# A change to a kernel

A Trainium2 kernel in raw Bass. Each change is traced through the code before it is run; then its result is given, and at the end why.

## The inputs

The reference program's inputs, by name, type and shape:

~~~text
L0_attn_a_x: float32 [4, 1024, 128]
L0_attn_a_Wk: float32 [128, 128]
L0_attn_a_Wq: float32 [128, 128]
L0_attn_a_Wv: float32 [128, 128]
L0_attn_a_Wo: float32 [128, 128]
L0_attn_a_bo: float32 [128]
L0_attn_a_kln_w: float32 [8]
L0_attn_a_kln_b: float32 [8]
L0_attn_a_qln_w: float32 [8]
L0_attn_a_qln_b: float32 [8]
L0_attn_b_ternary_factor_u: float32 [1024, 128]
L0_attn_b_ternary_factor_v: float32 [1024, 128]
L0_ffn_ln1_g: float32 [128]
L0_ffn_ln1_b: float32 [128]
L0_ffn_attn_w: float32 [128, 128]
L0_ffn_ln2_g: float32 [128]
L0_ffn_ln2_b: float32 [128]
L0_ffn_gate_w: float32 [8, 128]
L0_ffn_gate_proj: float32 [8, 512, 128]
L0_ffn_up_proj: float32 [8, 512, 128]
L0_ffn_down_proj: float32 [8, 128, 512]
~~~

## The kernel

This version passes the check below. Parts that the changes do not touch are left out, as marked.

~~~python
from contextlib import ExitStack
import concourse.bass as bass
from concourse import mybir
F32 = mybir.dt.float32
F32R = mybir.dt.float32r
BF16 = mybir.dt.bfloat16
U32 = mybir.dt.uint32
I32 = mybir.dt.int32
ALU = mybir.AluOpType
ACT = mybir.ActivationFunctionType
AX = mybir.AxisListType
P = 128
BATCH, SEQ, DIM = 4, 1024, 128
TILES = SEQ // P
ALL = BATCH * TILES
HALF = 512
EPS = 1e-5
HEADS, HD = 16, 8
GROUP = 4
GROUPS = HEADS // GROUP
STACK = P // GROUP
MASKED = -1e30
CH, RANK = 16, 64
MSG_SCALE = 0.03125
EXPERTS, INTER = 8, 512
BLOCKS = INTER // P
UNITS = EXPERTS * BLOCKS
GTOK = 4
TOP = 2
# ... lines 30 to 38 left out
ROW = DIM + 2
DUMP = TOP * ALL * P
# ... lines 41 to 49 left out
    def __init__(self, eng, sem, base=0):
        self.eng, self.sem, self.base, self.n = eng, sem, base, 0
# ... lines 52 to 55 left out
def row_moments(dve, link, stats, mean, spread, work, tiles, spread_twice=None):
# ... lines 57 to 76 left out
    both = k["x_dev"][:, plain.start:twice.stop]
# ... lines 78 to 80 left out
    both = slice(plain.start, twice.stop)
# ... lines 82 to 98 left out
def setup_phase(nc, d, k):
    with ExitStack() as ctx, ExitStack() as phase:
# ... lines 101 to 103 left out
        def sem(name):
            sems.append(ctx.enter_context(nc.semaphore(name)))
            return sems[-1]
# ... lines 107 to 120 left out
        head_sums = sb("head_sums", [P, 2 * HEADS])
# ... lines 122 to 261 left out
def attention_phase(nc, d, k):
    RINGS = 6
    HALVES_OF = 2
# ... lines 265 to 272 left out
    COLS = GTOK * DIM
    STEPS = ((0, 3), (3, 6), (6, 9), (9, 12), (12, 14), (14, 16))
    STEP_TILES = 3
    HEAD_STAGES, EARLY_UNITS = 5, 12
    with ExitStack() as ctx, ExitStack() as phase:
# ... lines 278 to 280 left out
        def sem(name):
            sems.append(ctx.enter_context(nc.semaphore(name)))
            return sems[-1]
        stats, mean, spread, work, dev, rstd, z = (k[n] for n in ("a_stats", "a_mean", "a_spread", "a_work", "a_dev", "a_rstd", "a_z"))
        zT = sb("a_zT", [P, SEQ])
# ... lines 286 to 497 left out
        def _(sp):
# ... lines 499 to 506 left out
            def spread(u, g, made):
# ... lines 508 to 510 left out
                for h in range(GROUP):
                    rows = head_rows(h)
# ... lines 513 to 542 left out
        def _(pe):
# ... lines 544 to 630 left out
            def count(u):
# ... lines 632 to 638 left out
            def group(u, b, g, prev, prep, follows, shifted, high=None):
                G, nb = GROUPS * b + g, (b + 1 if g == GROUPS - 1 else b)
                ahead, last_of_prev = (g + 1) % GROUPS, u.n
                score_made, stacks, z_made, normed, turned, shifted_high = {}, [], [], [], [], high
# ... lines 643 to 707 left out
            turned = [turn_tokens(u, n, normed[n]) for n in range(HALVES_OF)]
# ... lines 709 to 711 left out
        def _(act):
# ... lines 713 to 754 left out
            def head_turned_rows(u, i):
                src, cols = u.next(), slice(0, (STEPS[i][1] - STEPS[i][0]) * P)
# ... lines 757 to 834 left out
        def _(pool):
# ... lines 836 to 838 left out
            def affine(nb, a, heads=slice(0, HEADS)):
                one = qk[:, :, a, heads, :]
                rows = [P, TILES, heads.stop - heads.start, HD]
# ... lines 842 to 950 left out
        def _(dve):
# ... lines 952 to 977 left out
            def first_group(u, link):
                heads = slice(0, GROUP)
                rows = [P, TILES, GROUP, HD]
# ... lines 981 to 1067 left out
            def head_sums(u, i):
                t0, t1 = STEPS[i]
                own = early[:, t0:t1, 0:DIM]
                product = u.next()[:, 0:(t1 - t0) * HEAD_COLS].rearrange("p (t e) -> p t e", e=HEAD_COLS)
                u.wait_full(dve)
                dve.wait_ge(plain_done, (t1 - 1) // GTOK + 1)
                dve.tensor_tensor(own, own, product[:, :, 0:DIM], ALU.add).then_inc(head_taken, 1)
                dve.tensor_copy(raw_logits[:, t0:t1, :], product[:, :, DIM:]).then_inc(u.free(), 1)
                dve.wait_ge(head_taken, i + 1)
                for t in range(t0, t1):
                    ins = dve.bn_stats(flat_stats[:, t * 6:(t + 1) * 6], early[:, t, 0:DIM])
                ins.then_inc(head_stats, 1)
                return u.n
# ... lines 1081 to 1112 left out
            def take_counts(u):
                src = u.next()
                u.wait_full(dve)
                for i, to in enumerate((earlier_rows, tile_counts)):
                    dve.tensor_copy(to, src[:, i * ROUTE:(i + 1) * ROUTE].rearrange("p (t e) -> p t e", e=EXPERTS))
                dve.tensor_copy(k["numbers"][:, :], src[:, 2 * ROUTE:2 * ROUTE + NB]).then_inc(u.free(), 1)
                u.wait_emptied(dve, u.n)
# ... lines 1120 to 1267 left out
def moe_phase(nc, d, k, name, first_time, out_dram=None):
    GROUPS_ALL = ALL // GTOK
    HALF_GROUPS = GROUPS_ALL // HALVES
    COLS = GTOK * DIM
    DOWNS = EXPERTS
    CHUNKS = 3 * EXPERTS
    RAWS = 12
    FACTOR_PARTS = CH * DIM // HALF
    HALF_TILES = ALL // HALVES
# ... lines 1277 to 1279 left out
    PAIRS = GTOK // 2
# ... lines 1281 to 1283 left out
    with ExitStack() as ctx, ExitStack() as phase:
# ... lines 1285 to 1287 left out
        def sem(n):
            sems.append(ctx.enter_context(nc.semaphore(f"{name}_{n}")))
            return sems[-1]
# ... lines 1291 to 1297 left out
        rows = [k["rows0"], sb("rows1", [P, HALF_TILES, ROW])]
# ... lines 1299 to 1318 left out
        w_hi, w_lo = ([sb(f"w_{part}{i}", [P, UNITS * P], F32R) for i in range(2)] for part in ("hi", "lo"))
# ... lines 1320 to 1364 left out
        PIECE = UNITS * P // PIECES
# ... lines 1366 to 1368 left out
        factors = staged[:, :].rearrange("p (c z) -> p c z", z=DIM)
# ... lines 1370 to 1377 left out
        def groups(a):
# ... lines 1379 to 1383 left out
        def landing(a, g):
            side, at = (h, g) if not a else (flat_rows[g // 2], g % 2)
            return side[:, at * TOP * COLS:(at + 1) * TOP * COLS]
        @block.sync
        def _(sp):
            if not first_time:
                for i, w in enumerate(prepared):
                    for n in range(PIECES):
                        cols = slice(n * PIECE, (n + 1) * PIECE)
# ... lines 1393 to 1404 left out
            def keep_weights(piece):
                i, n = divmod(piece, KEPT)
                cols = slice(n * HALF, (n + 1) * HALF)
                sp.dma_start(k["weights"][i][:, cols].bitcast(F32), prepared[i][:, cols].bitcast(F32)).then_inc(weights_kept, 16)
            def kept_by(n):
                return KEPT * len(prepared) * (n - UNROLL) // (NB - UNROLL)
            def bring_back(a):
# ... lines 1412 to 1414 left out
                rows = back_rows[0:DUMP, :].rearrange("(t p n) e -> p t n e", p=P, n=TOP)
                for g in range(HALF_GROUPS):
                    at = a * HALF_TILES + g * GTOK
                    sp.dma_start(landing(a, g).rearrange("p (t n e) -> p t n e", n=TOP, e=DIM),
                                 rows[:, at:at + GTOK, :, :]).then_inc(landed[a * HALF_GROUPS + g], 16)
            if first_time:
                for rows, src in ((slice(0, RANK), "u"), (slice(RANK, P), "v")):
                    sp.dma_start(factors[rows], d[src].rearrange("(c r) z -> r c z", r=RANK)).then_inc(factors_in, 16)
# ... lines 1423 to 1442 left out
            def store(g):
                rows = out_dram.rearrange("b (n p) e -> p (b n) e", p=P)
                x = k["x"][:, :].rearrange("p (n e) -> p n e", e=DIM)
                sp.wait_ge(token_done, GTOK * (g + 1))
                sp.dma_start(rows[:, g * GTOK:(g + 1) * GTOK, :], x[:, g * GTOK:(g + 1) * GTOK, :]).then_inc(out_stored, 16)
# ... lines 1448 to 1456 left out
        def _(pe):
            def turn_weight(c):
# ... lines 1459 to 1463 left out
                turned = raw[c % RAWS].rearrange("p (q n) -> p n q" if chunk(c)[1] == 2 else "p (n q) -> p n q", n=BLOCKS)
# ... lines 1465 to 1467 left out
            def head(a):
# ... lines 1469 to 1478 left out
                for i, g in enumerate(mine):
# ... lines 1480 to 1483 left out
                    for j in range(PAIRS):
                        if q:
                            pe.wait_ge(product_free, PAIRS * (q - 1) + j + 1)
                        for t in range(2):
                            at = (2 * j + t) * P
# ... lines 1489 to 1493 left out
            def count(a):
# ... lines 1495 to 1499 left out
            if first_time:
# ... lines 1501 to 1503 left out
                for i in range(FACTOR_PARTS):
# ... lines 1505 to 1508 left out
                    for j in range(HALF // DIM):
                        at = i * HALF + j * DIM
# ... lines 1511 to 1524 left out
            def products(to, w, e, i):
                cols = ds(e * INTER, INTER)
# ... lines 1527 to 1578 left out
        def _(act):
            def normalise(g):
# ... lines 1581 to 1584 left out
                for t in range(GTOK):
                    at = g * GTOK + t
# ... lines 1587 to 1589 left out
            def keep_rows(a):
                act.wait_ge(second_scaled, a)
                for g in groups(a):
                    for t in range(GTOK):
                        at, mine = g * GTOK + t, g * GTOK + t - a * HALF_TILES
# ... lines 1595 to 1597 left out
            def weight_high(c):
                _, mat, cols = chunk(c)
                act.wait_ge(weight_full, c + 1)
                if mat == 2:
                    act.copy(w_down[:, cols], out[c % 2][:, :]).then_inc(down_taken, 1)
                else:
                    act.copy(w_hi[mat][:, cols], out[c % 2][:, :]).then_inc(weight_hi, 1)
# ... lines 1605 to 1637 left out
            def high_rows(b):
# ... lines 1639 to 1641 left out
                act.copy(t_hi[b % TURNS][:, :], t32[b % TURNS][:, :]).then_inc(t_hi_ready, 1)
            def copy_turned(b):
# ... lines 1644 to 1647 left out
                act.copy(innerT[p][:, :], inner_turn[p][:, :]).then_inc(innerT_ready[p], 1)
# ... lines 1649 to 1665 left out
        def _(pool):
# ... lines 1667 to 1674 left out
            def send(a, j):
                t, n = j // TOP, j % TOP
                to = row_of[:, n, a * HALF_TILES + t:a * HALF_TILES + t + 1]
                pool.indirect_dma_start(sent_rows[:, :], bass.IndirectOffsetOnAxis(ap=to, axis=0),
                                        rows[a][:, t, :], None).then_inc(sent[a], 16)
# ... lines 1680 to 1696 left out
            for g in groups(1):
                pool.wait_ge(added, PAIRS * (g - GROUPS_BEFORE + 1))
                cols = slice(g * COLS, (g + 1) * COLS)
                pool.tensor_tensor(k["x"][:, cols], k["x"][:, cols], h[:, cols], ALU.add).then_inc(x_summed, 1)
# ... lines 1701 to 1708 left out
        def _(dve):
# ... lines 1710 to 1720 left out
            def weight_low(c):
                e, mat, cols = chunk(c)
                dve.wait_ge(weight_hi, c + 1)
                dve.tensor_tensor(w_lo[mat][:, cols], out[c % 2][:, :], w_hi[mat][:, cols].bitcast(F32), ALU.subtract).then_inc(weight_free, 1)
            def head(a):
                for i, g in enumerate(groups(a)):
                    dve.wait_ge(late_y_done, i + 1)
                    for j in range(PAIRS):
                        mine = pair_tiles(g, j)
                        dve.wait_ge(product_full, PAIRS * (g - GROUPS_BEFORE) + j + 1)
# ... lines 1731 to 1734 left out
                    if i:
                        dve.wait_ge(added, PAIRS * (g - GROUPS_BEFORE))
# ... lines 1737 to 1739 left out
                dve.wait_ge(added, PAIRS * (g - GROUPS_BEFORE + 1))
# ... lines 1741 to 1745 left out
                dve.wait_ge(product_free, PAIRS * (g - GROUPS_BEFORE + 1))
# ... lines 1747 to 1785 left out
            def take_counts(a):
                dve.wait_ge(counts_full, a)
                dve.tensor_copy(kept_tallies[:, :, :, :].rearrange("p n t e -> p (n t e)"), tally[a][:, 0:2 * FLAT]).then_inc(counts_taken, 1)
                dve.wait_ge(counts_taken, 1)
# ... lines 1790 to 1962 left out
def message_phase(nc, k):
    PAIRS = TILES // 2
    SIDE = TILES // 2
    MOVES = 16
# ... lines 1967 to 1969 left out
    CHANNELS = BATCH * CH
    LATE = ALL // HALVES
# ... lines 1972 to 1975 left out
    COLS = GTOK * DIM
    ROUTED = BATCH // HALVES
    STEPS = ((0, 3), (3, 6), (6, 9), (9, 12), (12, 14), (14, 16))
    SCALED_AT, STEPS_FROM, SECOND_AT, KEPT_FROM = 2, 4, 11, 13
    COUNT_AT, SENT_FROM, SENDS_EACH = 2, 4, 3
    with ExitStack() as ctx, ExitStack() as phase:
# ... lines 1982 to 1984 left out
        def sem(n):
            sems.append(ctx.enter_context(nc.semaphore(f"m_{n}")))
            return sems[-1]
# ... lines 1988 to 1992 left out
        zT_hi, zT_lo = sb("zT_hi", [P, SEQ], F32R), sb("zT_lo", [P, SEQ], F32R)
        w_hi, w_lo = ([sb(f"{n}{i}", [P, P], F32R) for i in range(2)] for n in ("w_hi", "w_lo"))
# ... lines 1995 to 1997 left out
        tok = [sb(f"tok{i}", [P, 2, TILES, RANK]) for i in range(2)]
        sig = [[sb(f"sig{i}{s}", [P, SEQ]) for s in range(2)] for i in range(2)]
        turned = [sb(f"turned{g}", [P, 4, 4, 8, STACK]) for g in range(2)]
        sigT = [sb(f"sigT{g}", [P, 4, 4, 8, STACK]) for g in range(2)]
# ... lines 2002 to 2026 left out
        best, second, open_rows, half_blocks, firsts = (k[n] for n in ("best", "second", "open_rows", "half_blocks", "firsts"))
        f_ps = [ps(f"f_ps{s}", SEQ) for s in range(2)]
        v2_ps, v1_ps = ps("v2_ps", HALF), ps("v1_ps", HALF)
# ... lines 2030 to 2037 stand in the diff
            sem(n) for n in ("v2_taken", "v1_taken", "fin_w_ready", "fin_full", "msg_added", "msg_full", "x_added"))
        factors_swapped, v2_high, v1_high, fin_high = (
# ... lines 2040 to 2047 left out
            sem(n) for n in ("chosen_ready", "counts_full", "counts_taken", "places_ready"))
        landed = [sem(f"landed{i}") for i in range(2)]
        scattered = k["scattered", "f1"]
# ... lines 2051 to 2058 stand in the diff
        def permuted(tile, h):
            return tile.rearrange("p (s q a) -> p q s a", s=TILES, a=STACK)[:, 2 * h:2 * h + 2, :, :]
        def natural(tile):
            return tile.rearrange("p (q s a) -> p q s a", q=2, a=STACK)
# ... lines 2063 to 2077 left out
        def first(n):
            return isinstance(n, int) and n == 0
        def final(n):
            return isinstance(n, int) and n == CHANNELS - 1
        def at(c, number):
            return isinstance(c, int) and c == number
# ... lines 2084 to 2089 left out
        def sent_at(b, c, number):
            return b == ROUTED + 1 and at(c, number)
        @block.sync
        def _(sp):
            for to, of in ((slice(0, RANK), slice(RANK, P)), (slice(RANK, P), slice(0, RANK))):
                sp.dma_start(swapped_uv[to, :], k["uv"][of, :]).then_inc(factors_swapped, 16)
            def swap(m, p):
                sp.wait_ge(lo_ready, m + 1)
# ... lines 2098 to 2108 stand in the diff
                        sp.dma_start(sigT[1][j * STACK:(j + 1) * STACK, i, :, :, :],
                                     turned[1][i * STACK:(i + 1) * STACK, j, :, :, :]).then_inc(last_moved[a], 16)
            def bring_back(g):
                rows = k["back_rows"][0:DUMP, :].rearrange("(t p n) e -> p t n e", p=P, n=TOP)
                at = LATE + g * GTOK
                sp.dma_start(landing[g % 2][:, :, :, :], rows[:, at:at + GTOK, :, :]).then_inc(landed[g % 2], 16)
# ... lines 2115 to 2119 left out
            def body(b, c, n, p):
                if b == 0 and at(c, CH - 2):
                    sp.wait_ge(token_done, 2 * GTOK)
# ... lines 2123 to 2137 stand in the diff
            def turn_z(b):
                for i in range(2):
                    if b:
                        pe.wait_ge(msg_added, 2 * (b * CH - 3) + i + 1)
                    pe.wait_ge(z_ready, 2 * b + i + 1)
# ... lines 2143 to 2159 stand in the diff
                for j in range(STEPS[i][1] - STEPS[i][0]):
                    mm = pe.transpose(unit[0][:, j * P:(j + 1) * P], head_norm[:, j * DIM:(j + 1) * DIM], k["ident"][:, :])
                mm.then_inc(head_turned, 1)
            def head_products(n, i):
                pe.wait_ge(msg_added, 2 * (n - 2) + 2)
                pe.wait_ge(head_normT_ready, i + 1)
                for j in range(STEPS[i][1] - STEPS[i][0]):
                    mm = pe.matmul(unit[1][:, j * HEAD_COLS:(j + 1) * HEAD_COLS], head_normT[:, j * P:(j + 1) * P], k["head_w"][:, :],
                                   start=True, stop=True)
                mm.then_inc(head_product, 1)
            def count(n):
                pe.wait_ge(msg_added, 2 * (n - 2) + 2)
# ... lines 2172 to 2174 left out
                pe.matmul(unit[1][:, ROUTE:2 * ROUTE], k["ones"][:, :], flat, start=True, stop=True).then_inc(counts_full, 1)
            def by_token(m):
                pe.wait_ge(uv_taken, 2 * m + 2)
                for t in range(TILES):
                    for a in range(2):
                        rows = slice(a * RANK, (a + 1) * RANK)
                        to, part = unit[a][:, t * RANK:(t + 1) * RANK], tile_of(uv32[rows, :], t)
                        if t:
                            mm = pe.transpose(to, part, k["ident"][rows, rows])
                        else:
# ... lines 2185 to 2225 stand in the diff
                    for h in range(2):
                        mm = pe.matmul(v1_ps[h * RANK:(h + 1) * RANK, g * 2 * P:(g + 1) * 2 * P], tok[p][:, 1, jj, :],
                                       sigT[g][:, :, 2 * h:2 * h + 2, jj, :].rearrange("p i s a -> p s i a"), start=(jj == 0), stop=(jj == TILES - 1))
                mm.then_inc(p1_done, 1)
            def onto_last_sources(n, p):
                for a in range(2):
# ... lines 2232 to 2236 left out
                    for jj in range(TILES):
                        for h in range(2):
                            to = v1_ps[h * RANK:(h + 1) * RANK, 2 * P:4 * P].rearrange("r (s i a) -> r s i a", s=2, a=STACK)[:, :, mine, :]
# ... lines 2240 to 2251 stand in the diff
                        rows = slice(s * RANK, (s + 1) * RANK)
                        last = part == 1 and src is v2T_lo
                        mm = pe.matmul(unit[s][:, :], w[rows, part ^ s, :], src[rows, :], start=(part == 0 and w is fin_lo), stop=last)
                        if last:
                            mm.then_inc(fin_full, 1)
            def turn_message(b):
                pe.wait_ge(msg_added, 2 * (b + 1) * CH)
                for i in range(2):
                    if b + 1 < BATCH:
                        pe.wait_ge(uv_taken, 2 * ((b + 1) * CH + 2) + i + 1)
                    for t in range(4):
# ... lines 2263 to 2269 stand in the diff
                forces(n, 0, p)
                if not first(n):
                    onto_targets(n - 1, 2, 1 - p)
                    onto_targets(n - 1, 3, 1 - p)
                    if at(c, CH - 1) and b + 1 < BATCH:
                        turn_z(b + 1)
                    if taken is not None:
                        head_products(n, taken)
                    if sent_at(b, c, COUNT_AT):
# ... lines 2279 to 2292 stand in the diff
                    onto_sources(n - 1, 1, 1 - p)
                if turned is not None:
                    pe.wait_ge(head_normT_ready, turned + 1)
                if at(c, 1) and b:
                    turn_message(b - 1)
# ... lines 2298 to 2316 stand in the diff
            def deviation(i):
                mine = slice(i * LATE, (i + 1) * LATE)
                act.wait_ge(var_ready, i)
                act.activation(dev[:, mine], spread[:, mine], ACT.Sqrt).then_inc(dev_ready, 1)
            def high_z(b):
                for i in range(2):
                    act.wait_ge(z_full, 2 * b + i + 1)
                    act.copy(permuted(zT_hi[:, :], i), natural(unit[i][:, :])).then_inc(zT_high, 1)
            def empty_factors(m, p):
                if not first(m):
# ... lines 2327 to 2358 stand in the diff
                    act.wait_ge(p2_done, 4 * n + j - 1)
                    act.wait_ge(turn_ready, 8 * n + 2 * j - 2)
                for s in range(2):
                    act.activation(sig[j % 2][s][:, :], f_ps[s][:, :], ACT.Sigmoid).then_inc(sig_ready, 1)
            def high_targets(n):
                act.wait_ge(p2_done, 4 * n + 4)
                if not first(n):
                    act.wait_ge(fin_full, 2 * n)
                act.copy(v2T_hi[:, :], v2_ps[:, :]).then_inc(v2_high, 1)
            def high_sources(n, g):
                act.wait_ge(p1_done, 2 * n + g + 1)
                cols = slice(g * 2 * P, (g + 1) * 2 * P)
                act.copy(v1T_hi[:, cols], v1_ps[:, cols]).then_inc(v1_high, 1)
# ... lines 2372 to 2380 left out
            def head_turned_rows(i):
# ... lines 2382 to 2384 left out
                cols = slice(0, (STEPS[i][1] - STEPS[i][0]) * P)
                act.activation(head_normT[:, cols], unit[0][:, cols], ACT.Identity, bias=k["ident"][:, P - 1:P],
                               scale=k["below"][:, P - 1:P]).then_inc(head_normT_ready, 1)
            def keep_rows(i):
                act.wait_ge(early_summed, i // 2 + 1)
                act.wait_ge(second_scaled, 1)
                for t in range(2 * i, 2 * i + 2):
                    ins = act.activation(rows0[:, t, 0:DIM], rows0[:, t, 0:DIM], ACT.Identity, bias=away2[:, t:t + 1], scale=rstd2[:, t:t + 1])
# ... lines 2393 to 2399 stand in the diff
                if b == 1 and at(c, CH - 2):
                    deviation(1)
                sigmoids(n, 0)
                if not first(n):
                    high_targets(n - 1)
                    if at(c, CH - 1) and b + 1 < BATCH:
# ... lines 2406 to 2410 left out
                if turned is not None:
                    head_rows(turned)
                if routed_at(b, c, SECOND_AT + 1):
                    act.wait_ge(second_var, 1)
# ... lines 2415 to 2421 stand in the diff
                if turned is not None:
                    head_turned_rows(turned)
                if not final(n):
                    swap_high(n + 1, 1 - p)
# ... lines 2426 to 2433 stand in the diff
                ins = act.copy(sigT[1][j * STACK:(j + 1) * STACK, i, :, :, :], turned[1][i * STACK:(i + 1) * STACK, j, :, :, :])
            ins.then_inc(last_kept[1], 1)
            high_targets(CHANNELS - 1)
            high_sources(CHANNELS - 1, 0)
            high_sources(CHANNELS - 1, 1)
        @block.gpsimd
        def _(pool):
            def low_factors(m, p):
                pool.wait_ge(uv_taken, 2 * m + 2)
                pool.tensor_tensor(own_lo[p][:, :], uv32[:, :], own_hi[p][:, :].bitcast(F32), ALU.subtract).then_inc(lo_ready, 1)
            def message_weights(n, c):
                if not first(n):
                    pool.wait_ge(fin_full, 2 * n)
                sides = [k["uv"][:, ds(c * DIM, DIM)], swapped_uv[:, ds(c * DIM, DIM)]]
# ... lines 2448 to 2494 left out
        def _(dve):
# ... lines 2496 to 2537 left out
            def weights(m, c, p):
                if not (isinstance(m, int) and m < 2):
                    dve.wait_ge(uv_full, 2 * m - 2)
                src = k["uvT"][:, ds(c * P, P)]
                dve.tensor_scalar(w_hi[p][:, :], src, 1.0, None, ALU.mult).then_inc(w_high, 1)
                dve.wait_ge(w_high, m + 1)
                dve.tensor_tensor(w_lo[p][:, :], src, w_hi[p][:, :].bitcast(F32), ALU.subtract).then_inc(w_ready, 1)
            def turn(n, j, s):
                g, q = j // 2, 2 * s + j % 2
                if j % 2 == 0 and s == 0 and not first(n):
                    dve.wait_ge(shuffled[g], 256 * n)
                dve.wait_ge(sig_ready, 8 * n + 2 * j + s + 1)
                dve.transpose(turned[g][:, :, q, :, :], sig[j % 2][s][:, :].rearrange("p (t j a) -> p j t a", j=4, a=STACK)).then_inc(turn_ready, 1)
# ... lines 2551 to 2553 left out
            def empty_sources(n, g):
                dve.wait_ge(v1_high, 2 * n + g + 1)
                cols = slice(g * 2 * P, (g + 1) * 2 * P)
                dve.tensor_tensor(v1T_lo[:, cols], v1_ps[:, cols], v1T_hi[:, cols].bitcast(F32), ALU.subtract).then_inc(v1_taken, 1)
            def add_message(n, fresh):
                for i in range(2):
# ... lines 2560 to 2564 left out
                    else:
                        dve.wait_ge(msg_added, 2 * n)
                        ins = dve.tensor_tensor(mine, mine, more, ALU.add)
                    ins.then_inc(msg_added, 1)
            def add_to_x(b):
                for i in range(2):
                    dve.wait_ge(msg_full, 2 * b + i + 1)
                    x4 = k["x"][:, b * TILES * DIM + i * HALF:b * TILES * DIM + (i + 1) * HALF]
                    dve.tensor_tensor(x4, x4, unit[i][:, :], ALU.add).then_inc(x_added, 1)
# ... lines 2574 to 2580 left out
            def head_sums(i):
                t0, t1 = STEPS[i]
                own = rows0[:, t0:t1, 0:DIM]
                product = unit[1][:, 0:(t1 - t0) * HEAD_COLS].rearrange("p (t e) -> p t e", e=HEAD_COLS)
                dve.wait_ge(head_product, i + 1)
                dve.wait_ge(plain_done, (t1 - 1) // GTOK + 1)
                dve.tensor_tensor(own, own, product[:, :, 0:DIM], ALU.add).then_inc(head_taken, 1)
                dve.tensor_copy(raw_logits[:, t0:t1, :], product[:, :, DIM:]).then_inc(head_taken, 1)
# ... lines 2589 to 2624 left out
            def take_counts():
                dve.wait_ge(counts_full, 1)
                for i, to in enumerate((earlier_rows, tile_counts)):
                    ins = dve.tensor_copy(to, unit[1][:, i * ROUTE:(i + 1) * ROUTE].rearrange("p (t e) -> p t e", e=EXPERTS))
                ins.then_inc(counts_taken, 1)
                dve.wait_ge(counts_taken, 1)
# ... lines 2631 to 2673 left out
            def early_table():
                bounds = [P, FULL_NB, EXPERTS]
                numbers = k["numbers"][:, 0:FULL_NB].unsqueeze(2).broadcast_to(bounds)
                link(dve.tensor_tensor(at_block, numbers, firsts[:, 0, :].unsqueeze(1).broadcast_to(bounds), ALU.is_ge))
# ... lines 2678 to 2687 stand in the diff
                if not first(n):
                    empty_targets(n - 1)
                turn(n, 0, 1)
                if at(c, CH - 1) and b + 1 < BATCH:
                    low_z(b + 1)
# ... lines 2693 to 2706 stand in the diff
                    turn(n, 1, s)
                if not (at(c, CH - 2) or at(c, CH - 1)) or b + 1 < BATCH:
                    weights(n + 2, (c + 2) % CH if isinstance(c, int) else c + 2, p)
                if at(c, CH - 2) and b + 1 < BATCH:
                    normalise(b + 1)
                for s in range(2):
# ... lines 2713 to 2718 stand in the diff
                    for e in range(EXPERTS):
                        ins = dve.memset(rank[:, e:e + 1], float(EXPERTS - e))
                    link(ins)
# ... lines 2722 to 2731 left out
                if sent_at(b, c, 0):
                    route_second()
                if sent_at(b, c, COUNT_AT):
                    route_blocks(scan_counts())
                if sent_at(b, c, COUNT_AT + 1):
                    route_places()
                if sent_at(b, c, COUNT_AT + 2):
# ... lines 2739 to 2744 stand in the diff
                        link(done)
                        moments(1)
                for s in range(2):
                    turn(n, 3, s)
                if not first(n):
                    add_message(n - 1, at(c, 1))
            channels(dve, body)
            dve.wait_ge(turn_ready, 8 * CHANNELS)
# ... lines 2753 to 2828 left out
~~~

## The check

Each version is built for the chip and then run in the instruction-level simulator with its race detector on. The run must end, and the outputs must be finite and agree with the reference within bounds. A version can fail by a data race, a semaphore race, a deadlock, NaN or inf, wrong values, a read of memory that it has not written, or a refusal by the build. The simulator fills memory that was never written with NaN and refuses most reads of bytes that still belong to an earlier tile.

## Change 1, to the kernel above

~~~diff
--- before.py
+++ after.py
@@ -2030,8 +2030,9 @@
         unit = [ps(f"unit{i}", HALF) for i in range(2)]
         link_sem, var_ready, dev_ready, z_ready, z_full, zT_high, zT_ready = (
             sem(n) for n in ("link", "var_ready", "dev_ready", "z_ready", "z_full", "zT_high", "zT_ready"))
-        w_high, w_ready, uv_full, uv_taken, lo_ready, tok_full, tok_taken = (
-            sem(n) for n in ("w_high", "w_ready", "uv_full", "uv_taken", "lo_ready", "tok_full", "tok_taken"))
+        w_high, w_ready, uv_full, uv_taken, lo_ready, tok_full, targets_tok_taken = (
+            sem(n) for n in ("w_high", "w_ready", "uv_full", "uv_taken", "lo_ready", "tok_full", "targets_tok_taken"))
+        sources_tok_taken = sem("sources_tok_taken")
         f_full, sig_ready, p2_done, turn_ready, p1_done = (
             sem(n) for n in ("f_full", "sig_ready", "p2_done", "turn_ready", "p1_done"))
         v2_taken, v1_taken, fin_w_ready, fin_full, msg_added, msg_full, x_added = (
@@ -2051,8 +2052,9 @@
         sems.extend(scattered)
         sems.extend(k["sent", "f1"])
         swapped = [sem(f"swapped{i}") for i in range(2)]
+        straight_done = sem("straight_done")
         high_swapped = sem("high_swapped")
-        last_half_full, last_half_ready = sem("last_half_full"), sem("last_half_ready")
+        left_full, left_ready = sem("left_full"), sem("left_ready")
         shuffled = [sem(f"shuffled{g}") for g in range(2)]
         last_moved, last_kept = ([sem(f"{n}{a}") for a in range(2)] for n in ("last_moved", "last_kept"))
         block = phase.enter_context(nc.Block())
@@ -2098,11 +2100,11 @@
                 dst, src = swap_lo[p], own_lo[p]
                 sp.dma_start(dst[0:RANK, :].bitcast(F32), src[RANK:P, :].bitcast(F32)).then_inc(swapped[p], 16)
                 sp.dma_start(dst[RANK:P, HALF:SEQ].bitcast(F32), src[0:RANK, HALF:SEQ].bitcast(F32)).then_inc(swapped[p], 16)
-            def shuffle(n, g, groups):
-                for i in groups:
-                    for j in range(4):
-                        sp.dma_start(sigT[g][j * STACK:(j + 1) * STACK, i, :, :, :],
-                                     turned[g][i * STACK:(i + 1) * STACK, j, :, :, :]).then_inc(shuffled[g], 16)
+            def shuffle(n, g, first_move, moves):
+                for move in range(first_move, moves):
+                    i, j = divmod(move, 4)
+                    sp.dma_start(sigT[g][j * STACK:(j + 1) * STACK, i, :, :, :],
+                                 turned[g][i * STACK:(i + 1) * STACK, j, :, :, :]).then_inc(shuffled[g], 16)
             def shuffle_last():
                 for a in range(2):
                     for i, j in LAST_MOVED[a]:
@@ -2123,15 +2125,15 @@
                     for g in range(2, GROUPS_LATE):
                         bring_back(g)
                 sp.wait_ge(turn_ready, 8 * n + 4)
-                shuffle(n, 0, range(2))
+                shuffle(n, 0, 0, 6)
                 if not final(n):
                     swap(n + 1, 1 - p)
-                shuffle(n, 0, range(2, 4))
+                shuffle(n, 0, 6, MOVES)
                 sp.wait_ge(turn_ready, 8 * n + 8)
                 if final(n):
                     shuffle_last()
                 else:
-                    shuffle(n, 1, range(4))
+                    shuffle(n, 1, 0, MOVES)
             channels(sp, body)
         @block.tensor
         def _(pe):
@@ -2143,17 +2145,27 @@
                     for t in range(4):
                         mm = pe.transpose(unit[i][:, t * P:(t + 1) * P], z[:, 4 * i + t, :], k["ident"][:, :])
                     mm.then_inc(z_full, 1)
-            def factors(m, p, b, c):
+            def factor_products(p, crossed, signal):
+                for w, zT in ((w_lo, zT_hi), (w_hi, zT_hi), (w_hi, zT_lo)):
+                    start, stop = not crossed and w is w_lo, bool(crossed) and zT is zT_lo
+                    for s in range(2):
+                        i, rows = s ^ crossed, slice(s * RANK, (s + 1) * RANK)
+                        mm = pe.matmul(unit[i][:, :], w[p][rows, :], zT[rows, i * HALF:(i + 1) * HALF], start=start, stop=stop)
+                        if zT is zT_lo:
+                            mm.then_inc(signal, 1)
+            def factors_straight(m, p, b, c):
                 pe.wait_ge(w_ready, m + 1)
                 if at(c, 0):
                     pe.wait_ge(zT_ready, 2 * b + 2)
-                for i in range(2):
-                    if not (isinstance(m, int) and m < 3):
-                        pe.wait_ge(msg_added, 2 * (m - 3) + i + 1)
-                    cols = slice(i * HALF, (i + 1) * HALF)
-                    pe.matmul(unit[i][:, :], w_lo[p][:, :], zT_hi[:, cols], start=True, stop=False)
-                    pe.matmul(unit[i][:, :], w_hi[p][:, :], zT_hi[:, cols], start=False, stop=False)
-                    pe.matmul(unit[i][:, :], w_hi[p][:, :], zT_lo[:, cols], start=False, stop=True).then_inc(uv_full, 1)
+                if not (isinstance(m, int) and m < 3):
+                    pe.wait_ge(msg_added, 2 * (m - 3) + 2)
+                elif m:
+                    pe.wait_ge(targets_tok_taken, m)
+                    pe.wait_ge(sources_tok_taken, m)
+                factor_products(p, 0, straight_done)
+            def factors_crossed(m, p):
+                pe.wait_ge(straight_done, 2 * m + 2)
+                factor_products(p, 1, uv_full)
             def head_turn(m, i):
                 pe.wait_ge(uv_taken, 2 * m + 1)
                 pe.wait_ge(head_normed, i + 1)
@@ -2185,41 +2197,42 @@
                             mm = pe.matmul(to, part, k["ident"][rows, rows], start=True, stop=True)
                         if t == TILES - 1:
                             mm.then_inc(tok_full, 1)
-            def forces(n, j, p):
+            def forces(n, j, p, *only):
                 if j == 0:
                     pe.wait_ge(swapped[p], 16 * (n - p) + 32)
                     pe.wait_ge(high_swapped, n + 1)
-                if j:
+                if j % 2:
                     pe.wait_ge(sig_ready, 8 * n + 2 * j)
-                for h in range(2):
-                    if j == 0 and not first(n):
+                for h in only or range(2):
+                    if j % 2 == 0 and not (first(n) and j == 0):
                         if h == 0:
-                            pe.wait_ge(last_half_ready, n)
+                            pe.wait_ge(left_ready, 2 * n + j // 2)
                         else:
-                            pe.wait_ge(sig_ready, 8 * n)
+                            pe.wait_ge(sig_ready, 8 * n + 2 * j)
                     cols = slice(h * HALF, (h + 1) * HALF)
                     for lhs, rhs, start, stop in ((0, 1, True, False), (1, 1, False, False), (1, 0, False, True)):
                         for s in range(2):
                             rows = slice(s * RANK, (s + 1) * RANK)
                             u, v = ((own_lo, own_hi), (swap_lo, swap_hi))[s][lhs][p], ((swap_lo, swap_hi), (own_lo, own_hi))[s][rhs][p]
                             mm = pe.matmul(f_ps[s][:, cols], tile_of(u[rows, :], j + s * SIDE), v[rows, cols], start=start, stop=stop)
-                    if j == PAIRS - 1 and h == 0:
-                        mm.then_inc(last_half_full, 1)
-                mm.then_inc(f_full, 1)
-            def onto_targets(n, j, p, sides=(0, 1)):
+                    if j % 2 and h == 0:
+                        mm.then_inc(left_full, 1)
+                if h == 1:
+                    mm.then_inc(f_full, 1)
+            def onto_targets(n, j, p):
                 if j == 0:
-                    pe.wait_ge(tok_taken, 2 * n + 2)
+                    pe.wait_ge(targets_tok_taken, n + 1)
                     if not first(n):
                         pe.wait_ge(v2_taken, n)
                 pe.wait_ge(sig_ready, 8 * n + 2 * j + 2)
-                for s in sides:
+                for s in range(2):
                     for h in range(2):
                         mm = pe.matmul(v2_ps[h * RANK:(h + 1) * RANK, :], tok[p][:, 0, j + s * SIDE, :],
                                        sig[j % 2][s][:, h * HALF:(h + 1) * HALF], start=(j == 0 and s == 0), stop=(j == PAIRS - 1 and s == 1))
-                if s == 1:
-                    mm.then_inc(p2_done, 1)
+                mm.then_inc(p2_done, 1)
             def onto_sources(n, g, p):
                 pe.wait_ge(shuffled[g], 256 * n + 256)
+                pe.wait_ge(sources_tok_taken, n + 1)
                 if not (first(n) and g == 0):
                     pe.wait_ge(v1_taken, 2 * n + g)
                 for jj in range(TILES):
@@ -2240,12 +2253,12 @@
                             mm = pe.matmul(to, tok[p][:, 1, jj, :],
                                            sigT[1][:, mine, 2 * h:2 * h + 2, jj, :].rearrange("p i s a -> p s i a"), start=(jj == 0), stop=(jj == TILES - 1))
                 mm.then_inc(p1_done, 1)
-            def message(n, taken, count):
+            def message(n, emptied):
                 pe.wait_ge(v1_taken, 2 * n + 2)
                 pe.wait_ge(v2_taken, n + 1)
                 pe.wait_ge(fin_w_ready, n + 1)
-                for i in range(2):
-                    pe.wait_ge(taken, count + i)
+                for taken, count in emptied:
+                    pe.wait_ge(taken, count)
                 for part, w, src in ((0, fin_lo, v1T_hi), (0, fin_hi, v1T_hi), (0, fin_hi, v1T_lo),
                                      (1, fin_lo, v2T_hi), (1, fin_hi, v2T_hi), (1, fin_hi, v2T_lo)):
                     for s in range(2):
@@ -2263,7 +2276,8 @@
                         mm = pe.transpose(unit[i][:, t * P:(t + 1) * P], msgT[:, (4 * i + t) * P:(4 * i + t + 1) * P], k["ident"][:, :])
                     mm.then_inc(msg_full, 1)
             turn_z(0)
-            factors(0, 0, 0, 0)
+            factors_straight(0, 0, 0, 0)
+            factors_crossed(0, 0)
             by_token(0)
             def body(b, c, n, p):
                 turned, taken = turned_step(b, c), taken_step(b, c)
@@ -2279,14 +2293,18 @@
                         count(n)
                     onto_sources(n - 1, 0, 1 - p)
                 forces(n, 1, p)
-                onto_targets(n, 0, p)
                 if taken is not None:
                     pe.wait_ge(head_taken, 2 * taken + 2)
                 if sent_at(b, c, COUNT_AT):
                     pe.wait_ge(counts_taken, 1)
                 if not final(n):
-                    factors(n + 1, 1 - p, b + (1 if at(c, CH - 1) else 0), (c + 1) % CH if isinstance(c, int) else c + 1)
-                forces(n, 2, p)
+                    factors_straight(n + 1, 1 - p, b + (1 if at(c, CH - 1) else 0), (c + 1) % CH if isinstance(c, int) else c + 1)
+                forces(n, 2, p, 0)
+                if not final(n):
+                    factors_crossed(n + 1, 1 - p)
+                forces(n, 2, p, 1)
+                onto_targets(n, 0, p)
+                onto_targets(n, 1, p)
                 if turned is not None:
                     head_turn(n + 1, turned)
                 if not first(n):
@@ -2298,19 +2316,18 @@
                     pe.wait_ge(x_added, 2 * b)
                 if not final(n):
                     by_token(n + 1)
-                onto_targets(n, 1, p)
                 forces(n, 3, p)
                 if not first(n):
                     if final(n):
-                        message(n - 1, msg_added, 2 * (n - 2) + 1)
+                        message(n - 1, [(msg_added, 2 * (n - 2) + 2)])
                     else:
-                        message(n - 1, tok_taken, 2 * (n + 1) + 1)
+                        message(n - 1, [(targets_tok_taken, n + 2), (sources_tok_taken, n + 2)])
             channels(pe, body)
             onto_targets(CHANNELS - 1, 2, 1)
             onto_targets(CHANNELS - 1, 3, 1)
             onto_sources(CHANNELS - 1, 0, 1)
             onto_last_sources(CHANNELS - 1, 1)
-            message(CHANNELS - 1, msg_added, 2 * (CHANNELS - 2) + 1)
+            message(CHANNELS - 1, [(msg_added, 2 * (CHANNELS - 2) + 2)])
             turn_message(BATCH - 1)
         @block.scalar
         def _(act):
@@ -2327,32 +2344,32 @@
                     act.wait_ge(lo_ready, m)
                 for i in range(2):
                     cols = slice(i * HALF, (i + 1) * HALF)
-                    act.wait_ge(uv_full, 2 * m + i + 1)
+                    act.wait_ge(uv_full, 2 * m + 2)
                     act.copy(uv32[:, cols], unit[i][:, :])
                     act.copy(own_hi[p][:, cols], unit[i][:, :]).then_inc(uv_taken, 1)
-            def empty_tokens(m, p):
-                for i in range(2):
-                    act.wait_ge(tok_full, 2 * m + i + 1)
-                    act.copy(tok[p][:, i, :, :].rearrange("p t r -> p (t r)"), unit[i][:, :]).then_inc(tok_taken, 1)
+            def empty_sources_tokens(m, p):
+                act.wait_ge(tok_full, 2 * m + 2)
+                act.copy(tok[p][:, 1, :, :].rearrange("p t r -> p (t r)"), unit[1][:, :]).then_inc(sources_tok_taken, 1)
             def swap_high(m, p):
                 act.wait_ge(uv_taken, 2 * m + 2)
                 act.copy(swap_hi[p][0:RANK, :], uv32[RANK:P, :])
                 act.copy(swap_hi[p][RANK:P, HALF:SEQ], uv32[0:RANK, HALF:SEQ]).then_inc(high_swapped, 1)
-            def last_sigmoids(n):
-                act.wait_ge(p2_done, 4 * n + 2)
-                act.wait_ge(turn_ready, 8 * n + 4)
+            def halved_sigmoids(n, j):
+                if not (first(n) and j == 1):
+                    act.wait_ge(p2_done, 4 * n + j - 1)
+                    act.wait_ge(turn_ready, 8 * n + 2 * j - 2)
                 for h in range(2):
                     cols = slice(h * HALF, (h + 1) * HALF)
                     if h == 0:
-                        act.wait_ge(last_half_full, n + 1)
+                        act.wait_ge(left_full, 2 * n + j // 2 + 1)
                     else:
-                        act.wait_ge(f_full, 4 * n + PAIRS)
+                        act.wait_ge(f_full, 4 * n + j + 1)
                     for s in range(2):
                         ins = act.activation(sig[1][s][:, cols], f_ps[s][:, cols], ACT.Sigmoid)
                         if h == 1:
                             ins.then_inc(sig_ready, 1)
                     if h == 0:
-                        ins.then_inc(last_half_ready, 1)
+                        ins.then_inc(left_ready, 1)
             def sigmoids(n, j):
                 act.wait_ge(f_full, 4 * n + j + 1)
                 if not (first(n) and j < 2):
@@ -2393,7 +2410,7 @@
                 ins.then_inc(rows_kept, 1)
             high_z(0)
             empty_factors(0, 0)
-            empty_tokens(0, 0)
+            empty_sources_tokens(0, 0)
             swap_high(0, 0)
             def body(b, c, n, p):
                 turned = turned_step(b, c)
@@ -2415,7 +2432,7 @@
                     act.activation(rstd2[:, :], spread2[:, :], ACT.Sqrt).then_inc(second_dev, 1)
                 if isinstance(c, int) and 0 <= (b - ROUTED) * CH + c - KEPT_FROM < EARLY // 2:
                     keep_rows((b - ROUTED) * CH + c - KEPT_FROM)
-                sigmoids(n, 1)
+                halved_sigmoids(n, 1)
                 if not final(n):
                     empty_factors(n + 1, 1 - p)
                 sigmoids(n, 2)
@@ -2426,8 +2443,8 @@
                 if not first(n):
                     high_sources(n - 1, 1)
                 if not final(n):
-                    empty_tokens(n + 1, 1 - p)
-                last_sigmoids(n)
+                    empty_sources_tokens(n + 1, 1 - p)
+                halved_sigmoids(n, 3)
             channels(act, body)
             act.wait_ge(turn_ready, 8 * CHANNELS)
             for i, j in LAST_BY_ACT:
@@ -2678,10 +2695,14 @@
                 link(dve.tensor_reduce(expert_sum, at_block, AX.X, ALU.add))
                 dve.tensor_scalar(k["early_code"][:, :], expert_sum, -1.0, float(EXPERTS + 1), ALU.mult, ALU.add)
                 dve.tensor_scalar(k["early_expert"][:, :], expert_sum[0:1, :], -1.0, None, ALU.add)
+            def empty_targets_tokens(m, p):
+                dve.wait_ge(tok_full, 2 * m + 2)
+                dve.tensor_copy(tok[p][:, 0, :, :].rearrange("p t r -> p (t r)"), unit[0][:, :]).then_inc(targets_tok_taken, 1)
             normalise(0)
             for m in range(2):
                 weights(m, m, m)
             low_z(0)
+            empty_targets_tokens(0, 0)
             def body(b, c, n, p):
                 taken = taken_step(b, c)
                 turn(n, 0, 0)
@@ -2693,14 +2714,14 @@
                 late = ADDING.get((b, c)) if isinstance(c, int) else None
                 if late is not None:
                     add_experts(late, 0)
+                if taken is not None:
+                    head_sums(taken)
+                if sent_at(b, c, COUNT_AT):
+                    take_counts()
                 if not first(n):
                     empty_sources(n - 1, 0)
-                if taken is not None:
-                    head_sums(taken)
                 if sent_at(b, c, 0):
                     route_first()
-                if sent_at(b, c, COUNT_AT):
-                    take_counts()
                 if sent_at(b, c, COUNT_AT + 1):
                     route_firsts()
                 for s in range(2):
@@ -2713,6 +2734,8 @@
                     turn(n, 2, s)
                 if not first(n):
                     empty_sources(n - 1, 1)
+                if not final(n) and not (at(c, 1) and b):
+                    empty_targets_tokens(n + 1, 1 - p)
                 if taken is not None:
                     head_moments(taken)
                 if routed_at(b, c, SCALED_AT):
@@ -2739,6 +2762,7 @@
                     early_table()
                 if at(c, 1) and b:
                     add_to_x(b - 1)
+                    empty_targets_tokens(n + 1, 1 - p)
                 if late is not None:
                     done = add_experts(late, 1)
                     if late == GROUPS_LATE - 1:
~~~

### Trace

1. Hunks, in order.
   - Semaphores: `tok_taken` becomes `targets_tok_taken` and `sources_tok_taken`; `straight_done` is new; `last_half_*` becomes `left_*`.
   - SP `shuffle` takes move ranges 0..6 and 6..16.
   - `factors` splits into `factors_straight` and `factors_crossed`, on `unit[0..1]`, with K=64 row tiles.
   - `forces` takes `*only`; `left_full`/`left_ready` now serve j=1 and j=3.
   - `onto_targets` loses `sides`. `onto_sources` waits for tokens. `message` takes a list of waits.
   - PE body: `onto_targets(n, 0)` and `(n, 1)` now follow both halves of `forces(n, 2)`.
   - ACT: `uv_full` wait of 2m+2; `empty_sources_tokens`; `halved_sigmoids` for j=1 and 3.
   - DVE: `empty_targets_tokens`; `head_sums` and `take_counts` move ahead of `empty_sources(n-1, 0)`.

2. Shuffle. `divmod(move, 4)` for 0..5 and 6..15 gives the same 16 (i, j) pairs in the same order, so `shuffled[g]` still gains 256 per channel. The swap moves from after 8 moves to after 6, and its wait `lo_ready >= n+2` needs `uv_taken` for n+1, hence PE's crossed products in body n. Does PE need a later move of the same body first? Before them it runs `onto_sources(n-1, 0)`, needing `shuffled[0] >= 256n`, all from body n-1. No cycle.

3. Arithmetic of the split product. Straight: s=0 puts rows 0:64 into `unit[0]`, s=1 puts rows 64:128 into `unit[1]`. Crossed: `i = s ^ crossed` sends rows 0:64 to `unit[1]` with columns 512:1024 and rows 64:128 to `unit[0]`. Each unit gets both K halves of all three hi/lo terms. `start` is true only for straight `w_lo`, the first write of each bank; every later one adds. `stop` comes on the last crossed one. Only f banks are written in between, so no `first_mm` clears these bits.

4. Row tiles in one bank. The Trainium skill's PSUM page says different row tiles must not access one bank at once. Within a pass each bank has one row tile. Between passes, `pe.wait_ge(straight_done, 2 * m + 2)` waits for both final straight matmuls, each with its own increment at completion, two per m. That covers the earlier ones too, since matmuls complete in program order by the skill's TensorE page. The shapes, 64 rows by 128 stationary columns with 512 moving, also occur in `forces`.

5. Who last used the units before `factors_straight(m)`? m=0: `turn_z(0)`, covered by `zT_ready >= 2`. m=1 in body 0: `by_token(0)`, both taken counts >= 1. m=2 in body 1: `by_token(1)`, since `message(0)` comes later in that body; counts >= 2. m=3 in body 2: `message(0)`, `msg_added >= 2`. Middle m=n+1: `message(n-2)`, `msg_added >= 2(n-2)+2`, which equals 2(m-3)+2. Head products and counts on `unit[1]` are closed by `head_taken` and `counts_taken` before it. At a batch start `at(c, 0)` adds `zT_ready >= 2b+2`.

6. Reading the factors. The first `uv_full` increment now belongs to `unit[1]`. Would an unchanged per-half wait read the wrong unit? ACT waits 2m+2 for both halves, so it does not. `weights(m)` waits `uv_full >= 2m-2`, both crossed products of m-2, after which `w[p]` is free.

7. `uv32` reuse. ACT overwrites it in `empty_factors(n+1)`. Its readers by `by_token(n)` are done because ACT earlier ran `empty_sources_tokens(n)` with `tok_full >= 2n+2`. Although target tokens left ACT, this wait covers both transposes.

8. Token buffers. DVE writes `tok[1-p][:, 0]` in body n after `tok_full >= 2n+4`. The old readers are `onto_targets(n-1, 2)` and `(n-1, 3)`, ahead of `by_token(n+1)` on PE, and matmuls complete in order. ACT writes slot 1 after `onto_sources(n-1, 1)`, likewise ahead of it. New reads wait for `targets_tok_taken >= n+1` or `sources_tok_taken >= n+1`. The printed start of `onto_last_sources` shows no token wait, but it follows `onto_sources(CHANNELS - 1, 0)`, which has one. DVE's copy is fp32 PSUM to SBUF, which is legal.

9. After the tokens, `message(n-1)` writes both units once both counts reach n+2, the count for m=n+1. Final body 63 makes no tokens; `message(62)` waits `msg_added >= 2*61+2` and the tail `message(63)` waits 2*62+2. Both match the preceding message.

10. Forces and sigmoids. `left_ready` is 2n+1 after j=1 and 2n+2 after j=3. `forces(n, 2)` left waits 2n+1, and `forces(n+1, 0)` left waits 2n+2. The right waits are `sig_ready >= 8n+4` and 8(n+1). Odd j waits 8n+2 or 8n+6, the full preceding pair. `only=(0,)` gives no `f_full`; `only=(1,)` gives the single one, so 4 per channel holds. Halves of 512 fp32 are separate banks, so ACT may read the right while PE writes the left.

11. `sig[1]`. At j=1 ACT waits `p2_done >= 4n` and `turn_ready >= 8n`, the end of (n-1, 3). At j=3 it waits 4n+2 and 8n+4, the end of (n, 1). `turn(n, 1, 0)` waits 8n+3, counted on the right half, and ACT ran the left half earlier in its FIFO.

12. Deadlock, middle body. ACT `halved_sigmoids(n, 1)` needs `forces(n, 1)`. PE then runs straight, left of j=2 (needs `left_ready`), crossed (needs `straight_done`), right of j=2 (needs `sig_ready` 8n+4). ACT blocks in `empty_factors(n+1)` only after that sigmoid. ACT `sigmoids(n, 2)` waits `p2_done >= 4n+1`; `onto_targets(n, 0)` needs `targets_tok_taken >= n+1` from body n-1 and `v2_taken >= n` from early in DVE body n. The chain advances.

13. DVE's new wait. `empty_targets_tokens(n+1)` follows `turn(n, 2, s)` and `empty_sources(n-1, 1)`. PE's `by_token` needs `uv_taken`, `onto_sources(n-1, 1)` with `v1_taken >= 2n-1`, which DVE already gave, and the turned rows from ACT. At c=1 with b, `by_token` also needs `x_added` from DVE, a real cycle if DVE waited first. The guard `not (at(c, 1) and b)` skips the early call, and the late one stands after `add_to_x(b - 1)`. At the body's end `forces(n, 3)`, ACT's halves, DVE's turns and `message` follow in turn. `head_normed` producers are partly left out and cannot be counted.

14. The moved `head_sums` and `take_counts` need `head_products` and `count`, both ahead of `onto_sources(n-1, 0)` on PE. Moving them earlier frees `unit[1]` sooner. `sent_at` for step 0 and `COUNT_AT` are different channels, so `route_first` does not swap places with the count copy.

15. WAR on `sigT`. SP's first group waits `turn_ready >= 8n+4`, hence `forces(n, 1)`, issued after `onto_sources(n-1, 0)`; the second waits 8n+8, hence `forces(n, 3)`, after `onto_sources(n-1, 1)`. Both stay ordered.

16. Weighing. No printed line fails. The riskiest access is the crossed row tile adding into a bank another row tile has just written, closed by `straight_done >= 2m+2`; the riskiest wait is DVE's at c=1, closed by the guard. Two more semaphores and left-out uses of old names remain uncertain. The forecast is a pass.

Verdict before the run: it passes the check (chance of passing: 84 in 100).

### Result

The version passed the check. It also gave the right result on a Trainium2 chip.

## Why change 1 passed

A near version failed with a data race:

~~~text
PsumBankConflict: PSUM bank conflict (core 0): PE WRITE(m_unit1) and the earlier PE WRITE(m_unit1) both use PSUM bank 7, partitions 0-31, and nothing orders them: the earlier instruction is PE instruction #4578 and engine PE is only synchronized with PE instructions through #4576. PSUM collision: two Tensor Engine matmuls from different row tiles (stationary operands at SBUF partitions 64 and 0, tiling mode 64x128) write the same PSUM bank quadrant (partitions 0-127 and 0-127) without ordering. The PE array runs different row tiles of one tiling mode concurrently; on trn2 this is NRT error 1004 (PSUM_COLLISION) at 4 or more fp32 columns per matmul and silently wrong sums at 1-2 columns.
[cut]
~~~

From that version to this one (the hunks that bear on the fault; 4 others are left out):

~~~diff
--- before.py
+++ after.py
@@ -2053,4 +2053,5 @@
         sems.extend(k["sent", "f1"])
         swapped = [sem(f"swapped{i}") for i in range(2)]
+        straight_done = sem("straight_done")
         high_swapped = sem("high_swapped")
         left_full, left_ready = sem("left_full"), sem("left_ready")
@@ -2145,5 +2146,13 @@
                         mm = pe.transpose(unit[i][:, t * P:(t + 1) * P], z[:, 4 * i + t, :], k["ident"][:, :])
                     mm.then_inc(z_full, 1)
-            def factors(m, p, b, c):
+            def factor_products(p, crossed, signal):
+                for w, zT in ((w_lo, zT_hi), (w_hi, zT_hi), (w_hi, zT_lo)):
+                    start, stop = not crossed and w is w_lo, bool(crossed) and zT is zT_lo
+                    for s in range(2):
+                        i, rows = s ^ crossed, slice(s * RANK, (s + 1) * RANK)
+                        mm = pe.matmul(unit[i][:, :], w[p][rows, :], zT[rows, i * HALF:(i + 1) * HALF], start=start, stop=stop)
+                        if zT is zT_lo:
+                            mm.then_inc(signal, 1)
+            def factors_straight(m, p, b, c):
                 pe.wait_ge(w_ready, m + 1)
                 if at(c, 0):
@@ -2210,5 +2218,6 @@
                     if j % 2 and h == 0:
                         mm.then_inc(left_full, 1)
-                mm.then_inc(f_full, 1)
+                if h == 1:
+                    mm.then_inc(f_full, 1)
             def onto_targets(n, j, p):
                 if j == 0:
@@ -2268,5 +2277,6 @@
                     mm.then_inc(msg_full, 1)
             turn_z(0)
-            factors(0, 0, 0, 0)
+            factors_straight(0, 0, 0, 0)
+            factors_crossed(0, 0)
             by_token(0)
             def body(b, c, n, p):
~~~

The riskiest place is the projection split into two K=64 halves. In this version `i, rows = s ^ crossed, slice(s * RANK, (s + 1) * RANK)` makes each `unit` bank receive stationary rows 0:64 in one pass and 64:128 in the other. The message and the PSUM skill page give the deciding rule: different row tiles may not write one bank quadrant concurrently, and software must order them.

The body of the near version's `factors` is not printed, but that version had no `straight_done` semaphore. Its message names two PE writes of `m_unit1`, stationary operands at partitions 64 and 0, the earlier being #4578 while PE was synchronized only through #4576. Which two products these are cannot be read from the printed lines, but a straight s=1 product followed by a crossed s=0 product would fit.

This version finishes all three straight terms first, and each final matmul increments `straight_done`. `pe.wait_ge(straight_done, 2 * m + 2)` then holds the crossed pass. Within a pass each bank sees one row tile. `forces(n, 2, p, 0)` between the passes writes only `f_ps`, so the banks' bits and sums stay. Change 1 also adds the waits under `elif m:` on both token counts, ordering m=1 and 2 behind `by_token`; whether the near version had them is not printed. What the near version does on a chip: not run here.

The trace in hindsight. Step 4 decided it: it states the row-tile rule and closes it with `straight_done`, and step 3 shows each bank still gets all six products.

Step 2 is false at one point: "so `shuffled[g]` still gains 256 per channel". In the final channel SP calls `shuffle_last()` for group 1, which increments `last_moved`, so `shuffled[1]` gains nothing from `shuffle` there. Nothing breaks: `onto_last_sources` takes the place of `onto_sources(n, 1)`.

The recounted values in steps 5, 8, 9, 10 and 13 hold. Step 13 left `head_normed` open because its producers are left out, and step 8 relied on the printed start of `onto_last_sources`; the pass settles both for this run. Step 16's doubt about two more semaphores is settled by the build.

To carry over. When a full-K matmul is split into two row tiles of one tiling mode that accumulate into the same PSUM bank, check that a completion wait or an explicit drain orders every change of row tile on that bank; finishing all terms of one row tile first leaves one change to guard.
